# A change to a kernel

A Trainium2 kernel in Tile for eight cores. Each change is traced through the code before it is run; then its result is given, and at the end why.

## The inputs

From the reference program:

~~~python
kernel_name = 'mk_prb_d2_jaxref_r8_7a3868'
~~~

The reference program's inputs, by name, type and shape, before any split over the cores:

~~~text
L0_attn_x: bfloat16 [4, 512, 128]
L0_attn_w_qkv: bfloat16 [128, 384]
L0_attn_w_out: bfloat16 [128, 128]
L0_ffn_w_up: bfloat16 [8, 512, 128]
L0_ffn_w_down: bfloat16 [8, 128, 512]
L0_ffn_b_up: bfloat16 [8, 512]
L0_ffn_b_down: bfloat16 [8, 128]
L0_ffn_w_router: bfloat16 [8, 128]
L1_attn_Wq: bfloat16 [128, 128]
L1_attn_bq: bfloat16 [128]
L1_attn_Wk: bfloat16 [128, 128]
L1_attn_bk: bfloat16 [128]
L1_attn_Wv: bfloat16 [128, 128]
L1_attn_bv: bfloat16 [128]
L1_attn_Wo: bfloat16 [128, 128]
L1_attn_bo: bfloat16 [128]
L1_ffn_w_gate: bfloat16 [352, 128]
L1_ffn_w_up: bfloat16 [352, 128]
L1_ffn_w_down: bfloat16 [128, 352]
~~~

## The kernel

This version passes the check below. Parts that the changes do not touch are left out, as marked.

~~~python
import numpy as np
import ml_dtypes
import concourse.bass as bass
import concourse.tile as tile
from concourse import mybir
from concourse.libnrt import (
    PhysicalAddress,
    get_dma_mask_from_physical,
    logical_to_physical_core_id,
)
F32 = mybir.dt.float32
BF = mybir.dt.bfloat16
H = mybir.dt.float16
I32 = mybir.dt.int32
I16 = mybir.dt.int16
U32 = mybir.dt.uint32
AF = mybir.ActivationFunctionType
ALU = mybir.AluOpType
X = mybir.AxisListType.X
NEG = -1e30
SC = float(1.0 / np.sqrt(8.0))
ALL8 = ("core_a", "core_b", "hbm")
def input_shard_spec():
    return {
        "L0_attn_x": (("core_a", "core_b"), None, None),
        "L0_ffn_w_up": (ALL8, None, None),
        "L0_ffn_w_down": (ALL8, None, None),
        "L0_ffn_b_up": (ALL8, None),
        "L1_ffn_w_gate": (ALL8, None),
        "L1_ffn_w_up": (ALL8, None),
    }
def _consts():
    p = np.arange(128)
    r = p % 32
    ident = np.eye(128, dtype=np.float32)
# ... lines 36 to 42 left out
    c2 = np.concatenate([ma.reshape(128, 512), mb.reshape(128, 512), i32, np.tile(i32, (1, 4))], 1).astype(ml_dtypes.bfloat16)
    kk = np.arange(64)
    m1 = np.where((kk[None] > r[:, None]) & (kk[None] <= r[:, None] + 32), 0.0, NEG)
    mfix = np.where(kk[None] < 32, NEG, 0.0) * np.ones((128, 1))
    L = np.zeros((128, 3, 128), np.float32)
# ... lines 48 to 51 left out
    m1 = m1 * np.ones((128, 1))
    pc = np.stack([np.concatenate([mfix, Lf.reshape(128, 384), m1, L.reshape(128, 384)], 1), np.concatenate([0 * mfix, L.reshape(128, 384), m1, L.reshape(128, 384)], 1)]).astype(ml_dtypes.bfloat16)
    iota8 = np.tile(np.arange(8, dtype=np.float32), (128, 1))
    return c1, c2, pc.reshape(256, 896), iota8
def kernel(tc, ins, outs):
    nc = tc.nc
    V, A, T, G, S = nc.vector, nc.scalar, nc.tensor, nc.gpsimd, nc.sync
# ... lines 59 to 69 left out
    ):
        def pa(dt=F32, shape=None):
            return psA.tile(shape or [128, 2, 512], dt, name="pa", tag="pa")
        def pe_(dt=F32, shape=None):
            return psE.tile(shape or [128, 512], dt, name="pe", tag="pe")
        nm = [0]
        def t(shape, dt, name=None):
            nm[0] += 1
            return sb.tile(shape, dt, name=name or f"t{nm[0]}", tag=f"u{nm[0]}")
# ... lines 79 to 92 left out
        S.dma_start(out=xa[:].rearrange("p (s t) d -> p s (t d)", s=2), in_=x[0, :, :].rearrange("(s p t) d -> p s (t d)", s=2, t=2))
        A.dma_start(out=c1[:], in_=c1_d[:, :])
        wqkv = t([128, 384], BF, "wqkv")
        S.dma_start(out=wqkv[:], in_=ins["L0_attn_w_qkv"][:, :])
        wup = t([128, 4, 128], BF)
        wdn = t([128, 512], BF)
        A.dma_start(out=wup[:], in_=ins["L0_ffn_w_up"][0, :, :].rearrange("(c p) d -> p c d", p=128))
        S.dma_start(out=wdn[:], in_=ins["L0_ffn_w_down"][0, :, :])
        bup = t([1, 512], BF)
        A.dma_start(out=c2[:], in_=c2_d[:, :])
        wdl = t([128, 352], BF)
        S.dma_start(out=wdl[:], in_=ins["L1_ffn_w_down"][:, :])
        pid = S.partition_id()
        s = pid % 2
        S.dma_start(out=bup[:], in_=ins["L0_ffn_b_up"][:, :])
        G.memset(xo[:, 2, :], 0.0)
        S.dma_start(out=xo[0:32, 2, :], in_=x[0, bass.ds(s * 224, 32), :])
        wr = t([8, 128], BF)
        S.dma_start(out=wr[:], in_=ins["L0_ffn_w_router"][:, :])
# ... lines 112 to 116 left out
        S.dma_start(out=wo0[0:64, :], in_=wo[bass.ds(s * 64, 64), :])
        S.dma_start(out=wo0[64:128, :], in_=wo[bass.ds(64 - s * 64, 64), :])
        S.dma_start(out=pc[:], in_=pc_d[bass.ds(s * 128, 128), :])
        bdn = t([8, 128], BF)
        S.dma_start(out=bdn[:], in_=ins["L0_ffn_b_down"][:, :])
        S.dma_start(out=iota8[:], in_=io_d[:, :])
        wq2 = t([44, 2, 128], BF)
        G.dma_start(out=wq2[:, 0, :], in_=ins["L1_ffn_w_gate"][:, :])
        G.dma_start(out=wq2[:, 1, :], in_=ins["L1_ffn_w_up"][:, :])
        S.dma_start(out=w1a[:, 384:512], in_=ins["L1_attn_Wo"][:, :])
# ... lines 127 to 129 left out
        ident = c1[:, 0:128]
# ... lines 131 to 133 left out
        MT = c2[:, 0:512].rearrange("p (c q) -> p c q", c=4)
        MT2 = c2[:, 512:1024].rearrange("p (c q) -> p c q", c=4)
        I32c = c2[:, 1024:1056]
        I32r = c2[:, 1056:1184]
        mfix, m1 = pc[:, 0:64], pc[:, 448:512]
        Lf = pc[:, 64:448].rearrange("p (b k) -> p b k", b=3)
        L = pc[:, 512:896].rearrange("p (b k) -> p b k", b=3)
# ... lines 141 to 152 left out
        G.tensor_copy(out=identh[:], in_=ident)
# ... lines 154 to 163 left out
        G.tensor_copy(out=identf[:], in_=ident)
# ... lines 165 to 167 left out
        with tc.collective(replica_groups=groups, shared_outs=[evA[:], evB[:], oTx[:], gath[:]], sems=4) as cc:
# ... lines 169 to 183 left out
            def heat(dst, n):
                T.matmul(dst[:, 0:n], lhsT=warm[:, 0:128], rhs=warm[:, 0:n], start=True, stop=True)
# ... lines 186 to 215 left out
            def tv(ap, i):
                return ap[:, 0:32] if i == 2 else ap[:, 32:288].rearrange("k (p t) -> k t p", t=2)[:, i, :]
# ... lines 218 to 220 left out
            def hrows(p, hh):
                return slice(32 * (2 * p + hh), 32 * (2 * p + hh) + 32)
            def proj(i, g, dst):
                T.matmul(dst[:], lhsT=ws[:, i, g, :, :].rearrange("p j r -> p (j r)"), rhs=xT[:], start=True, stop=True)
# ... lines 225 to 242 left out
            def tr_part(u):
                i, gs = u
                bank = pe_()
                mt = bank[:, 0:128].bitcast(H).rearrange("q (g k) -> q g k", g=2)
                for gi, g in enumerate(gs):
                    T.transpose(out=mt[:, gi, :], in_=m2[:, i, g, :, :].rearrange("q j r -> q (j r)"), identity=identh[:])
                mts[i, gs[0]] = (mt, bank)
            def add_part(u):
                i, gs = u
                ng = len(gs)
                cols = slice(128 * i, 128 * i + 128)
                g0 = gs[0]
                V.tensor_tensor(out=q_aug[:, g0:g0 + ng, cols], in0=mts[i, g0][0][:, 0:ng, :], in1=q_sb[:, g0:g0 + ng, cols], op=ALU.add)
            pts = {}
            def st_part(u, p):
# ... lines 258 to 260 left out
                cols = slice(128 * i, 128 * i + 128)
                pt2 = [mts[i, gs[0]][1] if p == 0 else pe_(), pe_()]
                for gi, g in enumerate(gs):
                    for jb in range(i + 1):
                        for hh in range(2):
                            rows = hrows(p, hh)
                            o = gi * n + 128 * jb
                            T.matmul(pt2[hh][:, o:o + 128], lhsT=k_sb[rows, g, 128 * jb:128 * jb + 128], rhs=q_aug[rows, g, cols], start=(gi == 0 and jb == 0), stop=False, skip_group_check=True)
                    for c in range(4):
                        for hh in range(2):
                            rows = hrows(p, hh)
                            o = gi * n + 128 * i + 32 * c
                            T.matmul(pt2[hh][:, o:o + 32], lhsT=MT2[rows, c, :], rhs=I32c[rows, :], start=False, stop=(c == 3), skip_group_check=True)
                for hh in range(2):
                    e = t([128, ng, i + 1, 128], H)
                    A.activation(e[:].rearrange("k g b q -> k (g b q)"), pt2[hh][:, 0:ng * n], AF.Exp)
                    for gi, g in enumerate(gs):
                        pts[i, g, 2 * p + hh] = e[:, gi]
            units = [(3, [0]), (3, [1]), (1, [0, 1]), (2, [0]), (2, [1]), (0, [0, 1])]
            am_w = {}
            def fq_head(key, src, P, nb):
                am = t([P, nb, 1], F32)
                rsc = t([P, nb, 1], F32)
                V.tensor_reduce(out=am[:], in_=src, axis=X, op=ALU.max, apply_absolute_value=True)
                V.tensor_scalar(out=am[:], in0=am[:], scalar1=float((1 + 2.0 ** -21) / 6.0), scalar2=1e-12, op0=ALU.mult, op1=ALU.max)
                V.reciprocal(rsc[:], am[:])
                am_w[key] = (am, rsc)
            def fq_a(key, src, P, nb):
                am, rsc = am_w[key]
                v = t([P, nb, 16], F32)
                e = t([P, nb, 16], F32)
                G.tensor_tensor(out=v[:], in0=src, in1=rsc[:].broadcast_to([P, nb, 16]), op=ALU.mult)
                am_w[key] = (am, v, e)
            def fq_b(key):
                am, v, e = am_w[key]
                V.tensor_scalar(out=e[:].bitcast(I32), in0=v[:].bitcast(I32), scalar1=0x7F800000, scalar2=None, op0=ALU.bitwise_and)
                V.tensor_scalar(out=e[:], in0=e[:], scalar1=1.0, scalar2=1.5 * 2.0 ** 22, op0=ALU.max, op1=ALU.mult)
            def fq_c(key, P, nb, dst):
                am, v, e = am_w[key]
                G.tensor_tensor(out=v[:], in0=v[:], in1=e[:], op=ALU.add)
                G.tensor_tensor(out=v[:], in0=v[:], in1=e[:], op=ALU.subtract)
                G.tensor_tensor(out=dst, in0=v[:], in1=am[:].broadcast_to([P, nb, 16]), op=ALU.mult)
            wqd = t([44, 2, 128], BF)
            wdq = t([128, 384], BF)
# ... lines 305 to 310 left out
            proj(1, 0, pk)
            A.copy(k_sb[:, 0, :], pk[:])
            pq = pe_()
            proj(0, 0, pq)
            V.tensor_copy(out=q_sb[:, 0, 256:512], in_=pq[:, 256:512])
            A.copy(q_sb[:, 0, 0:256], pq[:, 0:256])
            V.tensor_copy(out=xo[:, 0:2, :], in_=xa[:, bass.ds(sv * 2, 2), :])
            pk1 = pe_()
            proj(1, 1, pk1)
            A.copy(k_sb[:, 1, :], pk1[:])
            s_part(units[0], 0)
            pq1 = pe_()
            proj(0, 1, pq1)
            A.copy(q_sb[:, 1, :], pq1[:])
            s_part(units[0], 1)
            A.copy(mineA[:, 512:1024], psd[:, 0:512])
            incA = cc.remote_dma_broadcast_einops(evA[:], mineA[:], remote_sem=cc.sems[0], repeat="R p f -> S p R f")
            cc.wait_inc(cc.sems[0], incA, acquire=[evA[:]])
            V.bn_stats(out=st[:, 4, :], in_=xo[:, 2, :])
            V.bn_aggr(out=mv[:, 4, :], in_=st[:, 4, :])
            psx = pe_(BF)
            T.transpose(out=psx[:, 384:392], in_=wr[:], identity=ident[0:8, 0:8])
            for i, m in enumerate(tks):
                T.transpose(out=psx[:, 128 * i:128 * i + m], in_=xo[0:m, i, :], identity=ident[0:m, 0:m])
            wr0 = t([128, 8], BF)
            A.copy(wr0[:], psx[:, 384:392])
            xoT = t([128, 288], BF)
            A.copy(xoT[:, 32:288].rearrange("d (p t) -> d t p", t=2), psx[:, 0:256].rearrange("d (t p) -> d t p", t=2))
            A.copy(xoT[:, 0:32], psx[:, 256:288])
            psv = pe_()
            for j in range(4):
                T.matmul(psv[:, 64 * j:64 * j + 64], lhsT=xT[:, 128 * j:128 * j + 128], rhs=wv[:], start=True, stop=True)
            A.copy(v_sb[:, :, :, 0:8], psv[:, 0:256].rearrange("p (j h r) -> p j h r", j=4, h=8))
            s_part(units[1], 0)
            psl = pe_()
            T.matmul(psl[:, 32:40], lhsT=cen, rhs=wr0[:], start=True, stop=True)
            wrT = t([128, 16], BF)
            A.copy(wrT[:, 0:8], psl[:, 32:40])
            A.activation(rs[:, 4:5], mv[:, 4:5, 1], AF.Ln, bias=eps[:])
            A.activation(rs[:, 4:5], rs[:, 4:5], AF.Exp, scale=-0.5)
            w1v = t([128, 128], H)
            psw1 = pe_()
            T.matmul(psw1[:, 0:384], lhsT=mhat, rhs=w1a[:, 0:384], start=True, stop=True)
            for a in range(2):
                A.activation(ws1[:, a, :, :, 0:8], psw1[:, 128 * a:128 * a + 128].rearrange("p (g j r) -> p g j r", g=4, j=4), AF.Copy, scale=(SC if a == 0 else 1.0))
            A.copy(w1v[:], psw1[:, 256:384])
            G.memset(ws1[0:1, 1, :, :, 8:9], 1.0)
            for a in range(2):
                G.tensor_scalar(out=ws1[0:1, a, :, :, 0:8], in0=b1a[:, 128 * a:128 * a + 128].rearrange("p (g j r) -> p g j r", g=4, j=4), scalar1=(SC if a == 0 else 1.0), scalar2=None, op0=ALU.mult)
            G.tensor_copy(out=w1v[0:1, :], in_=b1a[:, 256:384])
            tr_part(units[0])
            V.tensor_tensor(out=wrT[:, 8:16], in0=psl[:, 32:40], in1=wrT[:, 0:8], op=ALU.subtract)
            add_part(units[0])
            s_part(units[1], 1)
            for i, m in enumerate(tks):
                for a in range(2):
                    T.matmul(psl[0:m, 8 * i:8 * i + 8], lhsT=tv(xoT[:], i), rhs=wrT[:, 8 * a:8 * a + 8], start=(a == 0), stop=(a == 1))
# ... lines 368 to 372 left out
            W = t([128, 3, 8], F32)
            wtmp = t([128, 3, 8], F32)
            Wb = t([128, 3, 8], H)
            WT = t([8, 288], H)
            wt_d = nc.dram_tensor("wt_scr", [8, 288], H)
            Wbc = t([128, 8, 288], H)
            ups = {}
            def up(h):
                ps = pa()
                for c2i in range(2):
                    c = 2 * (h % 2) + c2i
                    T.matmul(ps[:, c2i, 0:288], lhsT=evA[:, h // 2, 128 * c:128 * c + 128], rhs=xoh[:], start=True, stop=True)
                ups[h] = ps
            pvt = {}
            def pv_part(i):
                po = pe_()
                for g in range(2):
                    for j in range(4):
                        h = 4 * g + j
                        for jb in range(i + 1):
                            T.matmul(po[:, 9 * h:9 * h + 9], lhsT=pts[i, g, j][:, jb, :], rhs=v_sb[:, jb, h, :], start=(jb == 0), stop=(jb == i))
                pvt[i] = po
            def pv_nrm(i):
                po = pvt[i]
                pv = po[:, 0:72].rearrange("p (h r) -> p h r", r=9)
                rec = t([128, 8, 1], F32)
                V.reciprocal(rec[:], pv[:, :, 8:9])
                on = t([128, 8, 8], H)
                V.tensor_tensor(out=on[:], in0=pv[:, :, 0:8], in1=rec[:].broadcast_to([128, 8, 8]), op=ALU.mult)
                pvt[i] = (po, on)
            def pv_tr(i):
                po, on = pvt[i]
                psT = po[0:64, 256:320].bitcast(H)
                T.transpose(out=psT, in_=on[:].rearrange("p h r -> p (h r)"), identity=identh[:])
                V.tensor_copy(out=oTs[:, 128 * i:128 * i + 128], in_=psT)
            for k in range(1, 6):
# ... lines 409 to 411 left out
                if k == 5:
                    psWT = pe_(H)
                    for i, m in enumerate(tks):
                        T.transpose(out=psWT[0:8, 128 * i:128 * i + m], in_=Wb[0:m, i, :], identity=identh[0:m, 0:m])
                    V.tensor_copy(out=WT[:, 32:288].rearrange("k (p t) -> k t p", t=2), in_=psWT[0:8, 0:256].rearrange("k (t p) -> k t p", t=2))
                    V.tensor_copy(out=WT[:, 0:32], in_=psWT[0:8, 256:288])
                    S.dma_start(out=wt_d[:, :], in_=WT[:])
                    S.dma_start(out=Wbc[:].rearrange("p e n -> p (e n)"), in_=wt_d[:, :].rearrange("e n -> (e n)").unsqueeze(0).broadcast_to([128, 2304]))
                tr_part(units[k])
                add_part(units[k])
# ... lines 422 to 424 left out
                if k == 1:
                    for i, m in enumerate(tks):
                        V.max(out=m8[0:m, i, :], in_=psl[0:m, 8 * i:8 * i + 8])
                    for i, m in enumerate(tks):
                        V.max_index(out=ix[0:m, i, :], in_max=m8[0:m, i, :], in_values=psl[0:m, 8 * i:8 * i + 8])
                    V.tensor_copy(out=ro[:, 0:2], in_=rs[:, bass.ds(sv * 2, 2)])
# ... lines 431 to 433 left out
                    V.tensor_copy(out=xoh[:, 0:32], in_=xT[:, bass.ds(sv * 224, 32)])
                    G.tensor_tensor(out=dd[:], in0=m8[:, :, 1], in1=m8[:, :, 0], op=ALU.subtract)
                    G.tensor_tensor(out=dd[:], in0=dd[:], in1=ro[:], op=ALU.mult)
                    G.tensor_copy(out=ixf[:], in_=ix[:, :, 0:2])
                    for i in range(3):
                        G.tensor_scalar(out=W[:, i, :], in0=iota8[:], scalar1=ixf[:, i, 0:1], scalar2=None, op0=ALU.is_equal)
                        G.tensor_scalar(out=wtmp[:, i, :], in0=iota8[:], scalar1=ixf[:, i, 1:2], scalar2=None, op0=ALU.is_equal)
                if k == 2:
                    A.activation(dd[:], dd[:], AF.Exp)
                    G.tensor_scalar(out=den[:], in0=dd[:], scalar1=1.0, scalar2=None, op0=ALU.add)
                if k == 3:
                    V.reciprocal(rw[:, :, 0], den[:])
                    G.tensor_tensor(out=rw[:, :, 1], in0=rw[:, :, 0], in1=dd[:], op=ALU.mult)
                    G.tensor_tensor(out=W[:], in0=W[:], in1=rw[:, :, 0:1].broadcast_to([128, 3, 8]), op=ALU.mult)
                    G.tensor_tensor(out=wtmp[:], in0=wtmp[:], in1=rw[:, :, 1:2].broadcast_to([128, 3, 8]), op=ALU.mult)
                    G.tensor_tensor(out=Wb[:], in0=W[:], in1=wtmp[:], op=ALU.add)
            st_part(units[5], 0)
            up(0)
            up(1)
            def heat_up(n):
                for i in range(n):
                    heat(ups[1][:, i % 2, 288:512], 224)
# ... lines 456 to 463 left out
            def gel(h):
                hss[h] = t([128, 2, 288], H)
                A.activation(hss[h][:], ups[h][:, :, 0:288], AF.Gelu)
            def mix(h):
                V.tensor_tensor(out=hss[h][:], in0=hss[h][:], in1=Wbc[:, h // 2, :].unsqueeze(1).broadcast_to([128, 2, 288]), op=ALU.mult)
            def down(h):
                for c in (2 * (h % 2), 2 * (h % 2) + 1):
                    T.matmul(yT[:, 0:288], lhsT=evA[:, h // 2, 512 + 128 * c:640 + 128 * c], rhs=hss[h][:, c % 2, :], start=False, stop=(h == 15 and c == 3))
            yT = pe_()
            T.matmul(yT[:, 0:288], lhsT=ident, rhs=xoT[:], start=True, stop=False)
            T.matmul(yT[:, 0:288], lhsT=bdn[:], rhs=WT[:], start=False, stop=False)
            pv_part(3)
            gel(0)
# ... lines 477 to 484 left out
            for h in range(2, 17):
                if h < 16:
                    gel(h)
                    if h < 14:
                        up(h + 2)
                if h >= 3:
                    down(h - 2)
                else:
                    down(0)
                if h < 16:
                    mix(h)
                if h == 2:
                    pv_tr(3)
                    pv_part(2)
                if h == 3:
                    pv_tr(1)
                    pv_nrm(2)
                    pv_part(0)
                if h == 4:
                    pv_tr(2)
                    pv_nrm(0)
                if h == 5:
                    pv_tr(0)
                if h == 5:
                    V.tensor_copy(out=oTx[0:64, 32:288], in_=oTs[:, bass.ds(sv * 256, 256)])
                    V.tensor_copy(out=oTx[0:64, 0:32], in_=oTs[:, bass.ds(sv * 224, 32)])
                    for arm in tc.SwitchCoreId([mybir.EngineType.Pool], n=128):
                        rank = arm.logical % 8
                        base = arm.logical - rank
                        def route(a, b):
                            pa_a = logical_to_physical_core_id(base + a, arm.node_id_4, trn_type="TRN2")
                            pa_b = logical_to_physical_core_id(base + b, arm.node_id_4, trn_type="TRN2")
                            return PhysicalAddress.from_phys(pa_b, node_id=arm.node_id_4), get_dma_mask_from_physical(pa_a, pa_b)
                        peer = rank ^ 1
                        pad, mask = route(rank, peer)
                        _, back = route(peer, rank)
                        kw = dict(remote_sem=cc.sems[1], pid=pad.pnc, routing_id=pad.rid, dma_engine_mask=mask)
                        if rank % 2 == 0:
                            cc.remote_dma(oTx[64:128, 0:288], oTs[0:64, 224:512], **kw)
                            n = 2
                        else:
                            cc.remote_dma(oTx[64:128, 32:288], oTs[0:64, 0:256], **kw)
                            cc.remote_dma(oTx[64:128, 0:32], oTs[0:64, 0:32], **kw)
                            n = 1
                        cc.wait_inc(cc.sems[1], n * bin(back).count("1"), acquire=[oTx[64:128, :]])
                if h == 6:
                    psq = pe_(BF)
                    for c in range(2):
                        T.transpose(out=psq[:, 44 * c:44 * c + 44], in_=wqd[:, c, :], identity=ident[0:44, 0:44])
                    V.tensor_copy(out=mineB[:], in_=psq[:, 0:88])
                    incB = cc.remote_dma_broadcast_einops(evB[:], mineB[:], remote_sem=cc.sems[3], repeat="R p f -> S p R f")
                    cc.wait_inc(cc.sems[3], incB, acquire=[evB[:]])
                if h == 3:
                    fq_b("d")
                    fq_c("d", 128, 22, wdq[:, 0:352].rearrange("p (n b) -> p n b", b=16))
                if h == 14:
                    T.matmul(yT[:, 0:288], lhsT=wo0[:], rhs=oTx[:], start=False, stop=False)
            down(15)
            A.preload_act_table_set("exp_and_others")
            x1Tf = t([128, 288], F32)
            V.tensor_copy(out=x1Tf[:], in_=yT[:, 0:288])
            px = pe_(F32, [128, 3, 128])
            for i, m in enumerate(tks):
                T.transpose(out=px[0:m, i, :], in_=tv(x1Tf[:], i), identity=identf[:])
            m2b = t([128, 4, 2, 4, 32], H)
            G.memset(m2b[:], 0.0)
            pst2 = [pa(), pa()]
            pvs = [pst2[j // 2][:, j % 2, :].rearrange("p (g t k) -> p g t k", t=2, g=4) for j in range(4)]
            for j in range(4):
                rows = slice(32 * j, 32 * j + 32)
                T.matmul(pvs[j][:].rearrange("p g t k -> p (g t) k"), lhsT=I32r[rows, :], rhs=m1[rows, :].unsqueeze(1).broadcast_to([32, 8, 64]), start=True, stop=False, tile_position=(32 * j, 0), skip_group_check=True)
            for j in range(4):
                rows = slice(32 * j, 32 * j + 32)
                T.matmul(pvs[j][0:32, :, 0, :], lhsT=I32c[rows, :], rhs=mfix[rows, :].unsqueeze(1).broadcast_to([32, 4, 64]), start=False, stop=False, tile_position=(32 * j, 0), skip_group_check=True)
            st1 = t([128, 3, 6], F32)
            mv1 = t([128, 3, 2], F32)
            rs1 = t([128, 3], F32)
            G.memset(mv1[:], 1.0)
            xh1 = t([128, 3, 128], H)
            G.memset(xh1[:, :, 0:1], 1.0)
            xc1 = t([128, 3, 128], F32)
            xn1 = t([128, 2, 128], F32)
            for i, m in enumerate(tks):
                V.bn_stats(out=st1[0:m, i, :], in_=px[0:m, i, :])
                if i:
                    V.bn_aggr(out=mv1[:, i - 1, :], in_=st1[:, i - 1, :])
            V.bn_aggr(out=mv1[0:32, 2, :], in_=st1[0:32, 2, :])
            V.tensor_scalar(out=rs1[:], in0=mv1[:, :, 1], scalar1=1e-5, scalar2=None, op0=ALU.add)
            G.tensor_tensor(out=rs1[:], in0=rs1[:], in1=mhalf[:], op=ALU.pow)
            for i, m in enumerate(tks):
                V.tensor_scalar(out=xc1[0:m, i, :], in0=px[0:m, i, :], scalar1=mv1[0:m, i, 0:1], scalar2=None, op0=ALU.subtract)
            ps1 = pe_(H)
            for i, m in enumerate(tks):
                V.tensor_scalar(out=xh1[0:m, i, 1:128], in0=xc1[0:m, i, 1:128], scalar1=rs1[0:m, i:i + 1], scalar2=None, op0=ALU.mult)
                T.transpose(out=ps1[:, 128 * i:128 * i + m], in_=xh1[0:m, i, :], identity=identh[0:m, 0:m])
            x1T = t([128, 288], H)
            for i in range(2):
                V.tensor_scalar(out=xn1[:, i, :], in0=xc1[:, i, :], scalar1=rs1[:, i:i + 1], scalar2=None, op0=ALU.mult)
            V.tensor_copy(out=x1T[:, 32:288].rearrange("d (p t) -> d t p", t=2), in_=ps1[:, 0:256].rearrange("d (t p) -> d t p", t=2))
            V.tensor_copy(out=x1T[:, 0:32], in_=ps1[:, 256:288])
            class Quant:
                def __init__(self, src, nb, dst):
                    self.src, self.nb, self.dst = src, nb, dst
                    self.am = t([128, nb, 1], F32)
                    self.rsc = t([128, nb, 1], F32)
                    self.v = t([128, nb, 16], H)
                    self.e = t([128, nb, 16], H)
                def scale(self):
                    self.s1()
                    self.s2()
                    self.s3()
                def s1(self):
                    V.tensor_reduce(out=self.am[:], in_=self.src, axis=X, op=ALU.max, apply_absolute_value=True)
                def s2(self):
                    V.tensor_scalar(out=self.am[:], in0=self.am[:], scalar1=float(1.0 / 6.0), scalar2=1e-12, op0=ALU.mult, op1=ALU.max)
                def s3(self):
                    V.reciprocal(self.rsc[:], self.am[:])
                def div(self, E):
                    E.tensor_tensor(out=self.v[:], in0=self.src, in1=self.rsc[:].broadcast_to([128, self.nb, 16]), op=ALU.mult)
                def step(self):
                    self.e1()
                    self.e2()
                def e1(self):
                    V.tensor_scalar(out=self.e[:].bitcast(I16), in0=self.v[:].bitcast(I16), scalar1=0x7C00, scalar2=None, op0=ALU.bitwise_and)
                def e2(self):
                    V.tensor_scalar(out=self.e[:], in0=self.e[:], scalar1=1.0, scalar2=768.0, op0=ALU.max, op1=ALU.mult)
                def round(self):
                    self.r1()
                    self.r2()
                def r1(self):
                    V.tensor_tensor(out=self.v[:], in0=self.v[:], in1=self.e[:], op=ALU.add)
                def r2(self):
                    V.tensor_tensor(out=self.v[:], in0=self.v[:], in1=self.e[:], op=ALU.subtract)
                def mul(self, E):
                    E.tensor_tensor(out=self.dst, in0=self.v[:], in1=self.am[:].broadcast_to([128, self.nb, 16]), op=ALU.mult)
            xq = t([128, 2, 128], BF)
            qx = Quant(xn1[:].rearrange("p a (n b) -> p (a n) b", b=16), 16, xq[:].rearrange("p a (n b) -> p (a n) b", b=16))
            qx.scale()
            qx.div(V)
            qx.step()
            qx.round()
            qx.mul(V)
            q1 = t([128, 4, 256], H)
            k1 = t([128, 4, 288], H)
            def qproj(g):
                ps = pe_()
                T.matmul(ps[:, 0:256], lhsT=ws1[:, 0, g, :, :].rearrange("p j r -> p (j r)"), rhs=x1T[:, 32:288], start=True, stop=True)
                A.copy(q1[:, g, :], ps[:, 0:256])
            def kproj(g, E):
                ps = pe_()
                T.matmul(ps[:, 0:288], lhsT=ws1[:, 1, g, :, :].rearrange("p j r -> p (j r)"), rhs=x1T[:], start=True, stop=True)
                if E is A:
                    A.copy(k1[:, g, :], ps[:, 0:288])
                else:
                    V.tensor_copy(out=k1[:, g, :], in_=ps[:, 0:288])
            def s1_main(g):
                for qt in range(2):
                    for c in range(4):
                        q0 = 128 * qt + 32 * c
                        for j in range(4):
                            rows = slice(32 * j, 32 * j + 32)
                            T.matmul(pvs[j][32 * c:32 * c + 32, g, qt, :], lhsT=q1[rows, g, q0:q0 + 32], rhs=k1[rows, g, q0:q0 + 64], start=False, stop=True, tile_position=(32 * j, 32 * c), skip_group_check=True)
            def s1_max(gh, jp):
                V.tensor_reduce(out=m2b[:, 2 * gh:2 * gh + 2, :, 2 * jp:2 * jp + 2, 8].rearrange("q g t j -> q j (g t)"), in_=pst2[jp][:, :, 256 * gh:256 * gh + 256].rearrange("p j (a k) -> p j a k", k=64), axis=X, op=ALU.max, negate=True)
            for g in range(3):
                qproj(g)
                kproj(g, A)
            s1_main(0)
            qproj(3)
            kproj(3, A)
            s1_main(1)
            s1_main(2)
            s1_main(3)
            psx = pe_(BF)
            for i in range(2):
                T.transpose(out=psx[:, 128 * i:128 * i + 128], in_=xq[:, i, :], identity=ident)
            xqT = t([128, 256], BF)
            A.copy(xqT[:], psx[:, 0:256])
            v1 = t([128, 3, 16, 9], H)
            G.memset(v1[:], 1.0)
            psv = pe_()
            ka = [(0, 128, 96), (96, 128, 96), (192, 96, 64)]
            for a, (k0, kn, qn) in enumerate(ka):
                T.matmul(psv[0:kn, 128 * a:128 * a + 128], lhsT=x1T[:, k0:k0 + kn], rhs=w1v[:], start=True, stop=True)
            A.copy(v1[:, 0:2, :, 0:8], psv[:, 0:256].rearrange("p (a h r) -> p a h r", a=2, h=16))
            A.copy(v1[0:96, 2, :, 0:8], psv[0:96, 256:384].rearrange("p (h r) -> p h r", h=16))
            psq2 = pe_(BF)
            for c in range(3):
                T.transpose(out=psq2[:, 128 * c:128 * c + 128], in_=wdq[:, 128 * c:128 * c + 128], identity=ident)
            wdT = t([128, 3, 128], BF)
            A.copy(wdT[:], psq2[:, 0:384].rearrange("p (c q) -> p c q", c=3))
            pgu = {}
            ths = {}
            def gate(i):
                pg = pe_()
                T.matmul(pg[:, 0:352], lhsT=xqT[:, 128 * i:128 * i + 128], rhs=evB[:, :, 0:44], start=True, stop=True)
                th = t([128, 352], F32)
                A.activation(th[:], pg[:, 0:352], AF.Tanh, scale=0.5)
                pgu[i, 0] = pg
                ths[i] = th
            def upp(i):
                pu = pe_()
                T.matmul(pu[:, 0:352], lhsT=xqT[:, 128 * i:128 * i + 128], rhs=evB[:, :, 44:88], start=True, stop=True)
                pgu[i, 1] = pu
            exs = [t([128, 352], F32) for _ in range(2)]
# ... lines 690 to 692 left out
            qh = [Quant(exs[i][:].rearrange("p (n b) -> p n b", b=16), 22, hqs[i][:, 0:352].rearrange("p (n b) -> p n b", b=16)) for i in range(2)]
            def stt_a(i):
                V.scalar_tensor_tensor(out=exs[i][:], in0=ths[i][:], scalar=1.0, in1=pgu[i, 0][:, 0:352], op0=ALU.add, op1=ALU.mult)
            def stt_b(i):
                V.scalar_tensor_tensor(out=exs[i][:], in0=exs[i][:], scalar=0.5, in1=pgu[i, 1][:, 0:352], op0=ALU.mult, op1=ALU.mult)
            qa1 = t([128, 4, 256], H)
            def t1(gh):
                for g in (2 * gh, 2 * gh + 1):
                    for qt in range(2):
                        T.transpose(out=mts1[gh][:, g % 2, qt, :], in_=m2b[:, g, qt, :, :].rearrange("p j r -> p (j r)"), identity=identh[:])
            def add1(gh):
                V.tensor_tensor(out=qa1[:, 2 * gh:2 * gh + 2, :], in0=mts1[gh][:].rearrange("p g t q -> p g (t q)"), in1=q1[:, 2 * gh:2 * gh + 2, :], op=ALU.add)
            o1T = t([128, 256], H)
            ess = {}
            stp = {}
            def st1_mask(a, jp):
                k0, kn, qn = ka[a]
                Lm = Lf if a == 0 else L
                ps = pa()
                stp[a, jp] = ps
                for b in range(qn // 32):
                    for jj in range(2):
                        rows = slice(32 * (2 * jp + jj), 32 * (2 * jp + jj) + 32)
                        T.matmul(ps[0:kn, jj, 0:4 * qn].rearrange("p (g q) -> p g q", g=4)[:, :, 32 * b:32 * b + 32], lhsT=Lm[rows, b, 0:kn], rhs=I32c[rows, :].unsqueeze(1).broadcast_to([32, 4, 32]), start=(b == 0), stop=False, tile_position=(32 * (2 * jp + jj), 0), skip_group_check=True)
            def st1_main(a, jp):
                k0, kn, qn = ka[a]
                ps = stp[a, jp]
                for g in range(4):
                    for jj in range(2):
                        rows = slice(32 * (2 * jp + jj), 32 * (2 * jp + jj) + 32)
                        T.matmul(ps[0:kn, jj, g * qn:g * qn + qn], lhsT=k1[rows, g, k0:k0 + kn], rhs=qa1[rows, g, k0:k0 + qn], start=False, stop=True, tile_position=(32 * (2 * jp + jj), 0), skip_group_check=True)
                e = t([kn, 2, 4 * qn], H)
                A.activation(e[:], ps[0:kn, :, 0:4 * qn], AF.Exp)
                ess[a, jp] = e
            pos = {}
            def pv1(a, jp):
                k0, kn, qn = ka[a]
                if jp == 0:
                    pos[a] = pe_()
                po = pos[a]
                for g in range(4):
                    for j in (2 * jp, 2 * jp + 1):
                        h = 4 * g + j
                        T.matmul(po[0:qn, 9 * h:9 * h + 9], lhsT=ess[a, jp][:, j % 2, g * qn:g * qn + qn], rhs=v1[0:kn, a, h, :], start=True, stop=True)
            def nrm1(a):
                k0, kn, qn = ka[a]
                pv = pos[a][0:qn, 0:144].rearrange("p (h r) -> p h r", r=9)
                rec = t([qn, 16, 1], F32)
                V.reciprocal(rec[:], pv[:, :, 8:9])
                on = t([qn, 16, 8], H)
                V.tensor_tensor(out=on[:], in0=pv[:, :, 0:8], in1=rec[:].broadcast_to([qn, 16, 8]), op=ALU.mult)
                pos[a, 1] = on
            def ot1(a, E):
                k0, kn, qn = ka[a]
                psT = pos[a][:, 256:256 + qn // 2].bitcast(H)
                T.transpose(out=psT, in_=pos[a, 1][:].rearrange("p h r -> p (h r)"), identity=identh[0:qn, 0:qn])
                if E is A:
                    A.copy(o1T[:, k0:k0 + qn], psT)
                else:
                    V.tensor_copy(out=o1T[:, k0:k0 + qn], in_=psT)
            hTs = {}
            def htr(i):
                psh = pe_(BF)
                for c in range(3):
                    T.transpose(out=psh[:, 128 * c:128 * c + 128], in_=hqs[i][:, 128 * c:128 * c + 128], identity=ident)
                hT = t([128, 3, 128], BF)
                A.copy(hT[:], psh[:, 0:384].rearrange("p (c q) -> p c q", c=3))
                hTs[i] = hT
            s1_max(0, 0)
            s1_max(0, 1)
            gate(0)
            upp(0)
            mts1 = [pe_(H, [128, 2, 2, 128])]
            t1(0)
            s1_max(1, 0)
            s1_max(1, 1)
            add1(0)
            stt_a(0)
            mts1.append(pe_(H, [128, 2, 2, 128]))
            t1(1)
            gate(1)
            st1_mask(0, 0)
            st1_mask(0, 1)
            add1(1)
            stt_b(0)
            upp(1)
            st1_main(0, 0)
            st1_main(0, 1)
            stt_a(1)
            qh[0].s1()
            stt_b(1)
            qh[0].s2()
            st1_mask(1, 0)
            st1_main(1, 0)
            pv1(0, 0)
            st1_mask(1, 1)
            st1_main(1, 1)
            pv1(0, 1)
            st1_mask(2, 0)
            st1_main(2, 0)
            pv1(1, 0)
            st1_mask(2, 1)
            st1_main(2, 1)
            qh[0].s3()
            qh[0].div(G)
            qh[1].s1()
            qh[1].s2()
            qh[1].s3()
            qh[0].e1()
            qh[1].div(V)
            qh[0].e2()
            qh[1].e1()
            qh[0].r1()
            nrm1(0)
            qh[0].r2()
            qh[0].mul(G)
            qh[1].e2()
            qh[1].r1()
            pv1(1, 1)
            ot1(0, A)
            qh[1].r2()
            nrm1(1)
            qh[1].mul(V)
            htr(0)
            pv1(2, 0)
# ... lines 818 to 822 left out
            def bias_o(i):
                T.matmul(pfs[i][:, 0:128], lhsT=ones1[:], rhs=b1a[:, 384:512], start=True, stop=False)
            def ffn_down(i, last):
                for c in range(3):
                    m = 128 if c < 2 else 96
                    T.matmul(pfs[i][:, 0:128], lhsT=hTs[i][0:m, c, :], rhs=wdT[0:m, c, :], start=False, stop=(last and c == 2))
            def outp(i, last):
                T.matmul(pfs[i][:, 0:128], lhsT=o1T[:].rearrange("k (p t) -> k t p", t=2)[:, i, :], rhs=w1a[:, 384:512], start=False, stop=last)
                if last:
                    fin(i)
            def fin(i):
                V.scalar_tensor_tensor(out=gath[:, 0, 128 * i:128 * i + 128], in0=pfs[i][:, 0:128], scalar=mv1[:, i, 0:1], in1=xc1[:, i, :], op0=ALU.add, op1=ALU.add)
            bias_o(0)
            ffn_down(0, False)
            bias_o(1)
            ot1(2, V)
            outp(0, True)
            outp(1, False)
            ffn_down(1, True)
            fin(1)
            man.__exit__(None, None, None)
            for arm in tc.SwitchCoreId([mybir.EngineType.Pool], n=128):
                rank = arm.logical % 8
                base = arm.logical - rank
                def route2(a, b):
                    pa_a = logical_to_physical_core_id(base + a, arm.node_id_4, trn_type="TRN2")
                    pa_b = logical_to_physical_core_id(base + b, arm.node_id_4, trn_type="TRN2")
                    return PhysicalAddress.from_phys(pa_b, node_id=arm.node_id_4), get_dma_mask_from_physical(pa_a, pa_b)
                if rank:
                    pad, mask = route2(rank, 0)
                    cc.remote_dma(gath[:, rank, :], gath[:, 0, :], remote_sem=cc.sems[2], pid=pad.pnc, routing_id=pad.rid, dma_engine_mask=mask)
                else:
                    n = sum(bin(route2(r, 0)[1]).count("1") for r in range(1, 8))
                    cc.wait_inc(cc.sems[2], n, acquire=[gath[:]])
            S.dma_start(out=out[:, :, :].rearrange("b (s p t) d -> p (b s) (t d)", s=2, t=2), in_=gath[:])
~~~

## The check

Each version is built for the chip and then run in the instruction-level simulator with its race detector on. The run must end, and the outputs must be finite and agree with the reference within bounds. A version can fail by a data race, a semaphore race, a deadlock, NaN or inf, wrong values, a read of memory that it has not written, or a refusal by the build. The simulator fills memory that was never written with NaN and refuses most reads of bytes that still belong to an earlier tile. Tile gives a tile its slot at its first write; tiles of one tag take their slots in the order in which the code first writes them, while other ready work may be reordered; a deadlock over slots is found when the kernel is built.

## Change 1, to the kernel above

~~~diff
--- before.py
+++ after.py
@@ -503,9 +503,9 @@
                 if h == 4:
                     pv_tr(2)
                     pv_nrm(0)
-                if h == 5:
+                if h == 6:
                     pv_tr(0)
-                if h == 5:
+                if h == 6:
                     V.tensor_copy(out=oTx[0:64, 32:288], in_=oTs[:, bass.ds(sv * 256, 256)])
                     V.tensor_copy(out=oTx[0:64, 0:32], in_=oTs[:, bass.ds(sv * 224, 32)])
                     for arm in tc.SwitchCoreId([mybir.EngineType.Pool], n=128):
@@ -527,7 +527,7 @@
                             cc.remote_dma(oTx[64:128, 0:32], oTs[0:64, 0:32], **kw)
                             n = 1
                         cc.wait_inc(cc.sems[1], n * bin(back).count("1"), acquire=[oTx[64:128, :]])
-                if h == 6:
+                if h == 7:
                     psq = pe_(BF)
                     for c in range(2):
                         T.transpose(out=psq[:, 44 * c:44 * c + 44], in_=wqd[:, c, :], identity=ident[0:44, 0:44])
@@ -549,13 +549,15 @@
             m2b = t([128, 4, 2, 4, 32], H)
             G.memset(m2b[:], 0.0)
             pst2 = [pa(), pa()]
-            pvs = [pst2[j // 2][:, j % 2, :].rearrange("p (g t k) -> p g t k", t=2, g=4) for j in range(4)]
-            for j in range(4):
-                rows = slice(32 * j, 32 * j + 32)
-                T.matmul(pvs[j][:].rearrange("p g t k -> p (g t) k"), lhsT=I32r[rows, :], rhs=m1[rows, :].unsqueeze(1).broadcast_to([32, 8, 64]), start=True, stop=False, tile_position=(32 * j, 0), skip_group_check=True)
-            for j in range(4):
-                rows = slice(32 * j, 32 * j + 32)
-                T.matmul(pvs[j][0:32, :, 0, :], lhsT=I32c[rows, :], rhs=mfix[rows, :].unsqueeze(1).broadcast_to([32, 4, 64]), start=False, stop=False, tile_position=(32 * j, 0), skip_group_check=True)
+            def pvs(j, gh):
+                return pst2[gh][:, j % 2, 256 * (j // 2):256 * (j // 2) + 256].rearrange("p (g t k) -> p g t k", g=2, t=2)
+            for gh in range(2):
+                for j in range(4):
+                    rows = slice(32 * j, 32 * j + 32)
+                    T.matmul(pvs(j, gh).rearrange("p g t k -> p (g t) k"), lhsT=I32r[rows, :], rhs=m1[rows, :].unsqueeze(1).broadcast_to([32, 4, 64]), start=(j < 2), stop=False, tile_position=(32 * j, 0), skip_group_check=True)
+                for j in range(4):
+                    rows = slice(32 * j, 32 * j + 32)
+                    T.matmul(pvs(j, gh)[0:32, :, 0, :], lhsT=I32c[rows, :], rhs=mfix[rows, :].unsqueeze(1).broadcast_to([32, 2, 64]), start=False, stop=False, tile_position=(32 * j, 0), skip_group_check=True)
             st1 = t([128, 3, 6], F32)
             mv1 = t([128, 3, 2], F32)
             rs1 = t([128, 3], F32)
@@ -571,11 +573,14 @@
             V.bn_aggr(out=mv1[0:32, 2, :], in_=st1[0:32, 2, :])
             V.tensor_scalar(out=rs1[:], in0=mv1[:, :, 1], scalar1=1e-5, scalar2=None, op0=ALU.add)
             G.tensor_tensor(out=rs1[:], in0=rs1[:], in1=mhalf[:], op=ALU.pow)
-            for i, m in enumerate(tks):
+            for i, m in enumerate(tks[0:2]):
                 V.tensor_scalar(out=xc1[0:m, i, :], in0=px[0:m, i, :], scalar1=mv1[0:m, i, 0:1], scalar2=None, op0=ALU.subtract)
             ps1 = pe_(H)
             for i, m in enumerate(tks):
-                V.tensor_scalar(out=xh1[0:m, i, 1:128], in0=xc1[0:m, i, 1:128], scalar1=rs1[0:m, i:i + 1], scalar2=None, op0=ALU.mult)
+                if i < 2:
+                    V.tensor_scalar(out=xh1[0:m, i, 1:128], in0=xc1[0:m, i, 1:128], scalar1=rs1[0:m, i:i + 1], scalar2=None, op0=ALU.mult)
+                else:
+                    V.tensor_scalar(out=xh1[0:m, i, 1:128], in0=px[0:m, i, 1:128], scalar1=mv1[0:m, i, 0:1], scalar2=rs1[0:m, i:i + 1], op0=ALU.subtract, op1=ALU.mult)
                 T.transpose(out=ps1[:, 128 * i:128 * i + m], in_=xh1[0:m, i, :], identity=identh[0:m, 0:m])
             x1T = t([128, 288], H)
             for i in range(2):
@@ -611,19 +616,14 @@
                 def round(self):
                     self.r1()
                     self.r2()
-                def r1(self):
-                    V.tensor_tensor(out=self.v[:], in0=self.v[:], in1=self.e[:], op=ALU.add)
-                def r2(self):
-                    V.tensor_tensor(out=self.v[:], in0=self.v[:], in1=self.e[:], op=ALU.subtract)
+                def r1(self, E=V):
+                    E.tensor_tensor(out=self.v[:], in0=self.v[:], in1=self.e[:], op=ALU.add)
+                def r2(self, E=V):
+                    E.tensor_tensor(out=self.v[:], in0=self.v[:], in1=self.e[:], op=ALU.subtract)
                 def mul(self, E):
                     E.tensor_tensor(out=self.dst, in0=self.v[:], in1=self.am[:].broadcast_to([128, self.nb, 16]), op=ALU.mult)
             xq = t([128, 2, 128], BF)
             qx = Quant(xn1[:].rearrange("p a (n b) -> p (a n) b", b=16), 16, xq[:].rearrange("p a (n b) -> p (a n) b", b=16))
-            qx.scale()
-            qx.div(V)
-            qx.step()
-            qx.round()
-            qx.mul(V)
             q1 = t([128, 4, 256], H)
             k1 = t([128, 4, 288], H)
             def qproj(g):
@@ -643,23 +643,32 @@
                         q0 = 128 * qt + 32 * c
                         for j in range(4):
                             rows = slice(32 * j, 32 * j + 32)
-                            T.matmul(pvs[j][32 * c:32 * c + 32, g, qt, :], lhsT=q1[rows, g, q0:q0 + 32], rhs=k1[rows, g, q0:q0 + 64], start=False, stop=True, tile_position=(32 * j, 32 * c), skip_group_check=True)
-            def s1_max(gh, jp):
-                V.tensor_reduce(out=m2b[:, 2 * gh:2 * gh + 2, :, 2 * jp:2 * jp + 2, 8].rearrange("q g t j -> q j (g t)"), in_=pst2[jp][:, :, 256 * gh:256 * gh + 256].rearrange("p j (a k) -> p j a k", k=64), axis=X, op=ALU.max, negate=True)
-            for g in range(3):
-                qproj(g)
-                kproj(g, A)
+                            T.matmul(pvs(j, g // 2)[32 * c:32 * c + 32, g % 2, qt, :], lhsT=q1[rows, g, q0:q0 + 32], rhs=k1[rows, g, q0:q0 + 64], start=False, stop=True, tile_position=(32 * j, 32 * c), skip_group_check=True)
+            def s1_max(gh, jj):
+                V.tensor_reduce(out=m2b[:, 2 * gh:2 * gh + 2, :, :, 8].rearrange("q g t (a b) -> q b a (g t)", b=2)[:, jj], in_=pst2[gh][:, jj, :].rearrange("p (a b k) -> p a b k", a=2, k=64), axis=X, op=ALU.max, negate=True)
+            qx.s1()
+            qx.s2()
+            qproj(0)
+            kproj(0, V)
+            qproj(1)
+            kproj(1, V)
+            qx.s3()
+            qx.div(G)
+            qproj(2)
+            kproj(2, A)
             s1_main(0)
             qproj(3)
+            s1_main(1)
             kproj(3, A)
-            s1_main(1)
             s1_main(2)
             s1_main(3)
-            psx = pe_(BF)
-            for i in range(2):
-                T.transpose(out=psx[:, 128 * i:128 * i + 128], in_=xq[:, i, :], identity=ident)
-            xqT = t([128, 256], BF)
-            A.copy(xqT[:], psx[:, 0:256])
+            s1_max(0, 0)
+            qx.e1()
+            qx.e2()
+            qx.r1(G)
+            qx.r2(G)
+            qx.mul(G)
+            s1_max(0, 1)
             v1 = t([128, 3, 16, 9], H)
             G.memset(v1[:], 1.0)
             psv = pe_()
@@ -721,8 +730,9 @@
                     for jj in range(2):
                         rows = slice(32 * (2 * jp + jj), 32 * (2 * jp + jj) + 32)
                         T.matmul(ps[0:kn, jj, g * qn:g * qn + qn], lhsT=k1[rows, g, k0:k0 + kn], rhs=qa1[rows, g, k0:k0 + qn], start=False, stop=True, tile_position=(32 * (2 * jp + jj), 0), skip_group_check=True)
-                e = t([kn, 2, 4 * qn], H)
-                A.activation(e[:], ps[0:kn, :, 0:4 * qn], AF.Exp)
+                e = t([kn, 2, 3 * qn + 128], H)
+                G.memset(e[:, :, 4 * qn:], 0.0)
+                A.activation(e[:, :, 0:4 * qn], ps[0:kn, :, 0:4 * qn], AF.Exp)
                 ess[a, jp] = e
             pos = {}
             def pv1(a, jp):
@@ -733,7 +743,7 @@
                 for g in range(4):
                     for j in (2 * jp, 2 * jp + 1):
                         h = 4 * g + j
-                        T.matmul(po[0:qn, 9 * h:9 * h + 9], lhsT=ess[a, jp][:, j % 2, g * qn:g * qn + qn], rhs=v1[0:kn, a, h, :], start=True, stop=True)
+                        T.matmul(po[:, 9 * h:9 * h + 9], lhsT=ess[a, jp][:, j % 2, g * qn:g * qn + 128], rhs=v1[0:kn, a, h, :], start=True, stop=True)
             def nrm1(a):
                 k0, kn, qn = ka[a]
                 pv = pos[a][0:qn, 0:144].rearrange("p (h r) -> p h r", r=9)
@@ -758,26 +768,29 @@
                 hT = t([128, 3, 128], BF)
                 A.copy(hT[:], psh[:, 0:384].rearrange("p (c q) -> p c q", c=3))
                 hTs[i] = hT
-            s1_max(0, 0)
-            s1_max(0, 1)
-            gate(0)
-            upp(0)
             mts1 = [pe_(H, [128, 2, 2, 128])]
             t1(0)
             s1_max(1, 0)
             s1_max(1, 1)
             add1(0)
-            stt_a(0)
             mts1.append(pe_(H, [128, 2, 2, 128]))
             t1(1)
-            gate(1)
             st1_mask(0, 0)
             st1_mask(0, 1)
             add1(1)
+            st1_main(0, 0)
+            psx = pe_(BF)
+            for i in range(2):
+                T.transpose(out=psx[:, 128 * i:128 * i + 128], in_=xq[:, i, :], identity=ident)
+            xqT = t([128, 256], BF)
+            A.copy(xqT[:], psx[:, 0:256])
+            gate(0)
+            st1_main(0, 1)
+            upp(0)
+            stt_a(0)
             stt_b(0)
+            gate(1)
             upp(1)
-            st1_main(0, 0)
-            st1_main(0, 1)
             stt_a(1)
             qh[0].s1()
             stt_b(1)
~~~

### Trace

1. The diff, hunk by hunk.
 - h loop: `pv_tr(0)`, the `oTx` copies and the Pool exchange move from h=5 to h=6; the `psq` block moves from h=6 to h=7.
 - `pvs` becomes a function: tile `pst2[gh]`, bank `j % 2`, columns `256 * (j // 2)` onward; the mask matmuls run per `gh`, with `start=(j < 2)`.
 - `xc1` is made for i = 0, 1 only; `xh1` for i = 2 reads `px`, with two pointer scalars.
 - `r1` and `r2` take an engine; the inline `qx` calls go.
 - Layer-1 scores: `s1_main` uses `pvs(j, g // 2)`, `s1_max(gh, jj)` is re-cut, the `qx` steps are interleaved, and the `psx`/`xqT` block leaves.
 - `e` widens to `3 * qn + 128` with a memset tail; `pv1` takes 128 stationary columns and writes all of `po`.
 - Tail order: `s1_max(0, *)` comes earlier; `psx`, `gate` and `upp` come later (tag "pe").

2. h loop. Does anything read `oTx` before the moved writes? The next reader is `T.matmul(yT[:, 0:288], lhsT=wo0[:], rhs=oTx[:]...` at h=14, after h=6. `po` of block 0 is written at h=3 and normalised at h=4, so `pv_tr(0)` at h=6 finds `on`. `psq` still comes after it in code, so the first-write order of tag "pe" is unchanged. The semaphores `cc.sems[1]` and `cc.sems[3]` keep their one send and one wait each, in the same order. This place holds.

3. `xc1` for i = 2. Is a dropped region still read? `fin` reads `xc1[:, i, :]` for i = 0 and 1, and `xn1` loops over `range(2)`. The new `xh1` line has one PSUM tensor input, `px`, and scalars `mv1[0:32, 2, 0:1]` and `rs1[0:32, 2:3]`, both F32 and so of the same dtype, as the Trainium skill's Vector page requires of two pointer scalars. Their writers, `bn_aggr` for block 2 and the `pow`, stand above. The arithmetic is the same.

4. `Quant`. `def r1(self, E=V)` evaluates V in the class body, inside `kernel`, where V is bound. `qx.div(G)`, `r1(G)`, `r2(G)` and `mul(G)` touch only SBUF tiles. The chain s1, s2, s3, div, e1, e2, r1, r2, mul keeps its order, and `xq` is complete in code before the moved transposes read it. fp16 is still written after each add, so the rounding constant 768 still acts.

5. Index check of the new score layout. For gh=0: j=0 is bank 0, columns 0–255; j=1 is bank 1, columns 0–255; j=2 is bank 0, columns 256–511; j=3 is bank 1, columns 256–511. 256 = g 2 × t 2 × k 64, and `m1` broadcast to [32, 4, 64] matches. `s1_max` splits j as (a b) with b=2, so b = j % 2 = jj and a = j // 2. The input splits 512 as a=2, b=4, k=64. The output [128, 2, 4] agrees with the reduced input, element for element.

6. Flags. Does j=2 with `start=False` add onto stale data? The j=0 matmul writes 128 partitions of bank 0 with `start=True`; per the PSUM page of the Trainium skill that clears the bits of the whole 2 KiB bank in all four quadrants. j=2 then finds columns 256–511 clear and overwrites. Its `mfix` matmul and `s1_main` add. The values would be right if the matmuls landed one after another.

7. Do they land one after another? The issue order is j = 0, 1, 2, 3 with `tile_position=(32 * j, 0)`: four distinct row tiles. Before, `pvs[j]` was `pst2[j // 2][:, j % 2, :]`, so j = 0..3 sat in four banks, one row tile each. Now row tile 0 and row tile 64 both write bank 0, quadrants 0–3, and row tiles 32 and 96 both write bank 1.
 The TensorE page says that matmuls on different row tiles run concurrently, with starts about 4 ns apart. j=0 streams 256 columns, over 100 ns warm, and j=2 is issued only one matmul later. The two therefore overlap in the array, on one bank.

8. Does anything order them? No other engine stands between them, and their columns are disjoint, so there is no value to wait for. Two instructions on TensorE get queue order only, and that is not enough across row tiles; the remedy named for this case is one PSUM tile per row tile. The PSUM page says that different row tiles cannot access one bank at the same time, that software must synchronise them, and that a collision of two such writes raises an error at 4 or more fp32 columns per matmul. 256 columns is far above that.

9. `s1_main`, first trip: g=0, qt=0, c=0. j=0 writes `pvs(0, 0)[0:32, 0, 0, :]` from tile (0, 0); j=2 writes `pvs(2, 0)[0:32, 0, 0, :]` from tile (64, 0): bank 0, quadrant 0, 64 columns each. A middle trip, g=1, qt=1, c=2, meets on partitions 64–95 of the same bank. The last, g=3, qt=1, c=3, meets on partitions 96–127 in `pst2[1]`. Every trip repeats the pair, on j=1 and j=3 as well.

10. Is the printed remainder free of such pairs? `st1_mask` and `st1_main` put row 32·(2jp+jj) in bank jj of a fresh tile, one row tile per bank. `st_part` gives each hh its own tile (partly left out). The pairing is new in this change.

11. Widened `e`. For qn=96 the tile is 416 wide, the activation covers 0–383 and the memset 384–415; the g=3 slice is 288–415. For qn=64 it is 320 wide, covered 0–255 and 256–319, and the g=3 slice is 192–319. All bytes are written. The extra output rows of `po` are finite and unread: `nrm1` takes `pos[a][0:qn, 0:144]`. Growth is about 1 KiB per partition.

12. Slots. "pa": the masks of a=0 need `pst2[0]` and `pst2[1]` back, whose last readers, the four `s1_max` calls, precede them and need nothing later. "pe" order becomes psv, psq2, two `mts1`, psx, pg0, pu0, pg1, pu1, then as before. The pool's depth is left out. If it is four, pg0 waits on the `wdT` copy, pu0 on `add1(0)`, pg1 on `add1(1)`, pu1 on the `xqT` copy; each is earlier in code. No cycle appears.

13. Weighing. Indices, flags, dtypes and slots close. What remains is steps 7–9: two row tiles writing one bank and quadrant with nothing to order them, met first in the mask matmuls. Forecast: a PSUM bank conflict, reported as a data race. The doubt is whether the simulator models overlap inside TensorE; if it runs matmuls strictly in turn, the values come out right and the version passes.

Verdict before the run: it fails with a data race (chance of passing: 46 in 100).

### Result

The version failed with a data race.

~~~text
concourse.bass_interp.WorkerRaceCondition: Worker process crashed during simulation: 2 (exit code 1), 4 (exit code 1), 6 (exit code 1)
Worker 2 raised bass_rust.PsumBankConflict: PSUM bank conflict (core 1): PE WRITE(pa_1449) and the earlier PE WRITE(pa_1449) both use PSUM bank 2, partitions 0-31, and nothing orders them: the earlier instruction is PE instruction #1179 and engine PE is only synchronized with PE instructions through #1174. PSUM collision: two Tensor Engine matmuls from different row tiles (stationary operands at SBUF partitions 0 and 64, tiling mode 32x128) write the same PSUM bank quadrant (partitions 0-127 and 0-127) without ordering. The PE array runs different row tiles of one tiling mode concurrently; on  [cut]
Prior Instruction I-1451 :  PE Matmult wait:S[DMAHW7_88]>=32 out=[dt.float32@pa_1449_set:[[1024, 128], [1, 256]]] in=[dt.bfloat16@pcst_114_set+448:[[896, 32], [0, 4], [1, 64]], dt.bfloat16@c2_113_set+1056:[[1184, 32], [1, 128]]] start_tensor_calc=True stop_tensor_calc=False tile_size=(32, 128) tile_position=(0, 0) ldweights=False  layer=timed_kernel
Current Instruction I-1453 :  PE Matmult out=[dt.float32@pa_1449_set+256:[[1024, 128], [1, 256]]] in=[dt.bfloat16@pcst_114_set+57792:[[896, 32], [0, 4], [1, 64]], dt.bfloat16@c2_113_set+76832:[[1184, 32], [1, 128]]] start_tensor_calc=False stop_tensor_calc=False tile_size=(32, 128) tile_position=(64, 0) ldweights=False  layer=timed_kernel
Prior Instruction Traceback:
File "kernel.py", line 557, in kernel
T.matmul(pvs(j, gh).rearrange("p g t k -> p (g t) k"), lhsT=I32r[rows, :], rhs=m1[rows, :].unsqueeze(1).broadcast_to([32, 4, 64]), start=(j < 2), stop=False, tile_position=(32 * j, 0), skip_group_check=True)
~~~

## Trying a fix

Steps 7 to 9 already found this fault. Prior `I-1451` at `tile_position=(0, 0)` and current `I-1453` at `(64, 0)` are the j=0 and j=2 masks in `pa_1449`, bank 2. Repair `pvs` so each row tile keeps one bank; that also separates j=1 from j=3 and `s1_main`.

~~~diff
--- before.py
+++ after.py
@@ -551,9 +551,9 @@
             pst2 = [pa(), pa()]
             def pvs(j, gh):
-                return pst2[gh][:, j % 2, 256 * (j // 2):256 * (j // 2) + 256].rearrange("p (g t k) -> p g t k", g=2, t=2)
+                return pst2[j // 2][:, j % 2, 256 * gh:256 * gh + 256].rearrange("p (g t k) -> p g t k", g=2, t=2)
             for gh in range(2):
                 for j in range(4):
                     rows = slice(32 * j, 32 * j + 32)
-                    T.matmul(pvs(j, gh).rearrange("p g t k -> p (g t) k"), lhsT=I32r[rows, :], rhs=m1[rows, :].unsqueeze(1).broadcast_to([32, 4, 64]), start=(j < 2), stop=False, tile_position=(32 * j, 0), skip_group_check=True)
+                    T.matmul(pvs(j, gh).rearrange("p g t k -> p (g t) k"), lhsT=I32r[rows, :], rhs=m1[rows, :].unsqueeze(1).broadcast_to([32, 4, 64]), start=(gh == 0), stop=False, tile_position=(32 * j, 0), skip_group_check=True)
                 for j in range(4):
                     rows = slice(32 * j, 32 * j + 32)
@@ -645,6 +645,6 @@
                             rows = slice(32 * j, 32 * j + 32)
                             T.matmul(pvs(j, g // 2)[32 * c:32 * c + 32, g % 2, qt, :], lhsT=q1[rows, g, q0:q0 + 32], rhs=k1[rows, g, q0:q0 + 64], start=False, stop=True, tile_position=(32 * j, 32 * c), skip_group_check=True)
-            def s1_max(gh, jj):
-                V.tensor_reduce(out=m2b[:, 2 * gh:2 * gh + 2, :, :, 8].rearrange("q g t (a b) -> q b a (g t)", b=2)[:, jj], in_=pst2[gh][:, jj, :].rearrange("p (a b k) -> p a b k", a=2, k=64), axis=X, op=ALU.max, negate=True)
+            def s1_max(gh, jp):
+                V.tensor_reduce(out=m2b[:, 2 * gh:2 * gh + 2, :, 2 * jp:2 * jp + 2, 8].rearrange("q g t j -> q j (g t)"), in_=pst2[jp][:, :, 256 * gh:256 * gh + 256].rearrange("p j (a k) -> p j a k", k=64), axis=X, op=ALU.max, negate=True)
             qx.s1()
             qx.s2()
~~~

Each of the four banks now has one row tile, so queue order is enough. The gh=0 mask clears its whole bank's bits; the gh=1 mask finds columns 256 to 511 clear and overwrites. `s1_max` reads the same halves again, and all four calls still precede `st1_mask`, so the "pa" slots come free. No memory is added. The remaining risk is a fault hidden behind the first, in the reordered "pe" slots, the Pool steps or the widened `e`. Chance of passing: 86 in 100.

The patched version passed the check.

The run confirms that one bank per row tile ends the conflict, though the patched version was not run on a chip. The patch cures the fault. It gives up the part of the change that put each `gh` half in its own tile, so `s1_max(0, ...)` now reads banks that `s1_main(2)` and `s1_main(3)` also write and can no longer overlap them. The split mask with `start=(gh == 0)` was not tested alone. No printed line shows another place to mend.

## Why change 1 failed

The deciding rule is on the PSUM and TensorE pages of the Trainium skill: different row tiles of one tiling mode run concurrently and may not write one bank × quadrant together; software must order them, and queue order does not. Before the change `pvs[j]` was `pst2[j // 2][:, j % 2, :]`, a bank for each row tile.

The fault is real on silicon: the PSUM page measured error 1004 for two such writes at four or more fp32 columns per matmul, and each of the two reported mask writes has 256.

The trace in hindsight. The forecast was right. Steps 7 and 8 decided it; step 9's `s1_main` pairs are the same clash but were not reached, since the mask matmuls stopped the simulation first. The result settles step 13's doubt: the race detector reports these two row tiles' writes because nothing orders them. Step 7 miscounts slightly: j=2 is issued two matmuls after j=0, with the j=1 mask between them, which leaves its conclusion as it is. Step 2 is wrong that `cc.sems[1]` keeps one send on every core: the arm for odd ranks makes two `cc.remote_dma` calls on it. The change moves these calls together with their wait and alters no count, so step 2's conclusion stands. Step 12's slot account rests on a guessed pool depth, `If it is four`, and step 10 on a partly left-out `st_part`. The patched version leaves alone the widened `e`, the moved `psx` and `gate` calls and the h=6 and h=7 moves, so its pass agrees with steps 2, 3, 4, 11 and 12, which found no fault there.

To carry over. When a change re-cuts PSUM tiles used by row-tiled matmuls, list the row tile and the bank of every write: two row tiles of one tiling mode in one bank and quadrant need an ordering, even with disjoint columns.
